# A change to a kernel

A Trainium2 kernel in raw Bass. Each change is traced through the code before it is run; then its result is given, and at the end why.

## The inputs

From the reference program:

~~~python
kernel_name = 'mk_vit_tower_cls_d2_tok_img1024_r4_51289d'
~~~

The reference program's inputs, by name, type and shape:

~~~text
x: float32 [4, 1, 512, 256]
cls_tok: float32 [1, 1, 256]
L0_tok_w_qkv: float32 [768, 256]
L0_tok_b_qkv: float32 [768]
L0_tok_w_out: float32 [256, 256]
L0_tok_b_out: float32 [256]
L0_attn_wq_w: float32 [256, 256]
L0_attn_wq_b: float32 [256]
L0_attn_wk_w: float32 [256, 256]
L0_attn_wk_b: float32 [256]
L0_attn_wv_w: float32 [256, 256]
L0_attn_wv_b: float32 [256]
L0_attn_wo_w: float32 [256, 256]
L0_attn_wo_b: float32 [256]
L0_ffn_moe_router: float32 [256, 8]
L0_ffn_moe_w13: float32 [8, 256, 1024]
L0_ffn_moe_w2: float32 [8, 512, 256]
L1_attn_Wq: float32 [256, 256]
L1_attn_bq: float32 [256]
L1_attn_Wk: float32 [256, 256]
L1_attn_bk: float32 [256]
L1_attn_Wv: float32 [256, 256]
L1_attn_bv: float32 [256]
L1_attn_Wo: float32 [256, 256]
L1_attn_bo: float32 [256]
L1_ffn_gate_wi: float32 [256, 1024]
L1_ffn_gate_bi: float32 [1024]
L1_ffn_gate_wo: float32 [1024, 256]
L1_ffn_gate_bo: float32 [256]
L1_ffn_exp_wi: float32 [8, 256, 1024]
L1_ffn_exp_bi: float32 [8, 1024]
L1_ffn_exp_wo: float32 [8, 1024, 256]
L1_ffn_exp_bo: float32 [8, 256]
~~~

## The kernel

This version passes the check below. Parts that the changes do not touch are left out, as marked.

~~~python
from contextlib import ExitStack, contextmanager
from itertools import groupby
import numpy as np
import concourse.bass as bass
from concourse import mybir
F32 = mybir.dt.float32
BF16 = mybir.dt.bfloat16
U32 = mybir.dt.uint32
I32 = mybir.dt.int32
ALU = mybir.AluOpType
ACT = mybir.ActivationFunctionType
AX_X = mybir.AxisListType.X
P = 128
B = 4
S = 512
D = 256
DC = D // P
NH = 16
HD = D // NH
NQ = S // P
NT = B * NQ
G = 4
HG = NH // G
STRIP = 32
SPLIT = 3
Q_ORDER = (2, 1, 0, 0, 0, 1)
K_ORDER = (0, 0, 0, 1, 2, 1)
PARTS = len(Q_ORDER)
NLOADS = len(list(groupby(Q_ORDER))) + len(list(groupby(K_ORDER))) + 1
E = 8
EPS = 1e-5
MASKED = -1e30
TAKEN = -3e38
K_TOP = 32
# ... lines 35 to 45 left out
EARLY = 3
FINISH_AFTER = 4
class Chip:
# ... lines 49 to 61 left out
        for dst, src in pairs:
            eng.dma_start(dst, src).then_inc(self.fetched, 16)
        self.fetches += len(pairs)
    def sbuf(self, stack, name, shape, dt):
        return stack.enter_context(self.nc.sbuf_tensor(name, shape, dt))
    def psum(self, stack, name, shape, dt=F32):
        return stack.enter_context(self.nc.psum_tensor(name, shape, dt))
    def sem(self, stack, name):
        sem = self.nc.alloc_semaphore(name)
        if stack is not self.stack:
            self.stage_sems.append(sem)
        return sem
def constants(c):
    nc = c.nc
    c.ident = c.sbuf(c.stack, "ident", [P, P], F32)
    c.ident_bf = c.sbuf(c.stack, "ident_bf", [P, P], BF16)
    c.mask_qk = c.sbuf(c.stack, "mask_qk", [P, P], BF16)
    c.mask_kq = c.sbuf(c.stack, "mask_kq", [P, P], BF16)
    c.pick_cls = c.sbuf(c.stack, "pick_cls", [B, B, P], F32)
    c.before = c.sbuf(c.stack, "before", [P, P], BF16)
# ... lines 82 to 88 left out
    with c.stage() as st:
        filled = c.sem(st, "const_filled")
        with nc.Block() as block:
            @block.gpsimd
            def _(pool):
# ... lines 94 to 104 left out
                pool.affine_select(out=c.mask_kq[:, :], in_=c.mask_kq[:, :], compare_op=ALU.is_ge, fill=MASKED,
                                   base=0, pattern=[[1, P]], channel_multiplier=-1).then_inc(filled, 1)
# ... lines 107 to 111 left out
                pool.memset(c.before[:, :], 1.0).then_inc(filled, 1)
# ... lines 113 to 118 left out
                pool.iota(c.steps[:, :], pattern=[[P, NT + 1]], base=0, channel_multiplier=0,
                          allow_small_or_imprecise_dtypes=True).then_inc(filled, 1)
                pool.wait_ge(filled, 17)
                pool.affine_select(out=c.before[:, :], in_=c.before[:, :], compare_op=ALU.is_gt, fill=0.0,
                                   base=0, pattern=[[1, P]], channel_multiplier=-1).then_inc(filled, 1)
                pool.affine_select(out=c.valid[:, NT:NT + 1], in_=c.valid[:, NT:NT + 1], compare_op=ALU.is_ge,
                                   fill=0.0, base=B - 1, pattern=[[0, 1]], channel_multiplier=-1).then_inc(filled, 1)
                pool.wait_ge(filled, 19)
def load_step(sp, c, b, g, q, k, v, loaded):
    heads = slice(g * HG, g * HG + HG)
    for dst, parts, order in ((q, c.qd[b], Q_ORDER), (k, c.kd[k.shape[2]][b], K_ORDER)):
        at = 0
        for part, run in groupby(order):
            n = len(list(run))
            src = parts[part:part + 1, :, heads, :]
            if n > 1:
                src = src.broadcast_to([n, HD, HG, dst.shape[2]])
# ... lines 136 to 145 stand in the diff
        hi = c.sbuf(st, f"{tag}_hi", [P, 4, S + 1], BF16)
        mid = c.sbuf(st, f"{tag}_mid", [P, 4, S + 1], BF16)
# ... lines 148 to 153 stand in the diff
            plain = c.sbuf(st, f"{tag}_plain", [P, 2, S], F32)
        ps = c.psum(st, f"{tag}_ps", [P, 2, S])
        ps_rot = c.psum(st, f"{tag}_ps_rot", [P, 2, S])
        ps_v = c.psum(st, f"{tag}_ps_v", [P, 2, S])
        ps_c = c.psum(st, f"{tag}_ps_c", [P, 2, S])
# ... lines 159 to 165 left out
        rest_ok = c.sem(st, f"{tag}_rest_ok")
        mid_ok = c.sem(st, f"{tag}_mid_ok")
        lo_ok = c.sem(st, f"{tag}_lo_ok")
        stored = [c.sem(st, f"{tag}_stored{i}") for i in range(4)]
# ... lines 170 to 175 stand in the diff
        block = st.enter_context(nc.Block())
        def span(k):
            return slice(0 if cls and k // 2 == 1 else 1, S + 1)
        @block.sync
        def _(sp):
            for i in range(4):
                sp.sem_inc(stored[i], 16)
            for b in range(B):
                for k in range(4):
                    which, gg = k // 2, k % 2
                    dst = (c.qd, c.kd[S + 1 if cls else S])[which]
                    for part, (tile, ok, free) in enumerate(((hi, hi_ok, 0), (mid, mid_ok, 0), (lo, lo_ok, 2))):
                        sp.wait_ge(ok, b * 4 + (k + 1 + free))
# ... lines 189 to 198 stand in the diff
        def _(pe):
            pe.wait_ge(c.fetched, fetched)
            if cls:
# ... lines 202 to 209 left out
            for b in range(B):
                for k in range(4):
                    which, gg = k // 2, k % 2
                    pe.wait_ge(full_ok, b * 4 + (k + 1))
                    for ch in range(DC):
                        mm = pe.matmul(ps[:, k % 2, :], w[:, ch, which * D + gg * P:which * D + gg * P + P],
                                       c.xt[:, ch, b, 1:S + 1], start=ch == 0, stop=ch == DC - 1)
                    if rope:
                        at = (3 + which) * D + gg * P
# ... lines 219 to 228 left out
        def _(dve):
# ... lines 230 to 235 left out
            if cls:
                dve.wait_ge(cls_mm, 1)
                for gg in range(DC):
                    dve.tensor_scalar(kcls[:, gg, :], ps_c[:, 0, gg * B:gg * B + B], qkb[:, gg, 1:2], None,
# ... lines 240 to 245 stand in the diff
                dve.wait_ge(tables, 2)
            per_image = 4 * turns + (2 if cls else 0)
            def split(b, k):
# ... lines 249 to 251 left out
                dve.tensor_tensor(rest[:, k % 2, span(k)], full[:, k % 2, span(k)], hi[:, k, span(k)],
                                  ALU.subtract).then_inc(rest_ok, 1)
                n = b * NQ + k
                dve.wait_ge(v_mm, n + 1)
                dve.tensor_tensor(va[:, bass.ds(n, 1), :, 0:HD].rearrange("p a h d -> p (a h) d"),
                                  ps_v[:, k % 2, 0:D].rearrange("p (h d) -> p h d", d=HD),
                                  vb[:, :].rearrange("p (h d) -> p h d", d=HD), ALU.add).then_inc(v_ok, 1)
            def image(b, before):
                done = 0
                for k in range(4):
# ... lines 262 to 265 left out
                    if cls and which == 1:
                        dve.tensor_copy(full[:, k % 2, 0:1], kcls[:, gg, bass.ds(b, 1)]).then_inc(turn_ok, 1)
                        done += 1
                    if rope:
                        dve.scalar_tensor_tensor(out=plain[:, k % 2, :], in0=ps[:, k % 2, :],
                                                 scalar=qkb[:, gg, which:which + 1], in1=cos[:, which, :],
                                                 op0=ALU.add, op1=ALU.mult).then_inc(turn_ok, 1)
# ... lines 273 to 293 left out
        def _(act):
            def second_part(b, k):
                act.wait_ge(rest_ok, b * 4 + (k + 3))
                act.activation(mid[:, k, span(k)], rest[:, k % 2, span(k)], ACT.Copy).then_inc(mid_ok, 1)
            def image(b, before):
                for k in range(4):
                    act.wait_ge(full_ok, b * 4 + (k + 3))
                    act.wait_ge(stored[k], b * step_stores + 16)
                    act.activation(hi[:, k, span(k)], full[:, k % 2, span(k)], ACT.Copy).then_inc(hi_ok, 1)
                    if k:
                        second_part(b, k - 1)
                    elif before:
                        second_part(b - 1, 3)
            image(0, False)
            with act.Fori(1, B) as b:
                image(b, True)
            second_part(B - 1, 3)
        @block.gpsimd
        def _(pool):
# ... lines 313 to 318 stand in the diff
                    pool.tensor_tensor(lo[:, k, span(k)], rest[:, k % 2, span(k)], mid[:, k, span(k)],
                                       ALU.subtract).then_inc(lo_ok, 1)
def attend(c, tag, causal, clear=False, fetch=()):
    nc = c.nc
    k0 = 1 if causal else 0
    units = NQ * HG
    plan = FIRST_PASS[causal]
    with c.stage() as st:
        qs = [c.sbuf(st, f"{tag}_qs{i}", [P, HG, S], BF16) for i in range(G)]
        ks = [c.sbuf(st, f"{tag}_ks{i}", [P, HG, S + k0], BF16) for i in range(G)]
        vs = [c.sbuf(st, f"{tag}_vs{i}", [P, NQ, P], F32) for i in range(G)]
        et = c.sbuf(st, f"{tag}_et", [P, 2, HG, S], F32)
        pv_rows = c.sbuf(st, f"{tag}_pv_rows", [P, S], F32)
        rowmax = c.sbuf(st, f"{tag}_rowmax", [P, 2, units], F32)
        top = c.sbuf(st, f"{tag}_top", [P, units], F32)
        cls_raw = c.sbuf(st, f"{tag}_cls_raw", [P, units], F32)
# ... lines 335 to 337 left out
        p_cls = c.sbuf(st, f"{tag}_p_cls", [P, 2, units], F32)
        v_cls = c.sbuf(st, f"{tag}_v_cls", [P, B, D], F32)
        cls_part = c.sbuf(st, f"{tag}_cls_part", [P, NQ, HG, HD], F32)
        raw = c.sbuf(st, f"{tag}_raw", [P, NQ, HG, HD], F32)
        den = c.sbuf(st, f"{tag}_den", [P, units], F32)
        rden = c.sbuf(st, f"{tag}_rden", [P, units], F32)
        ps_st = c.psum(st, f"{tag}_ps_st", [P, HG, S])
        ps_s = c.psum(st, f"{tag}_ps_s", [P, 2, S])
        ps_pv = c.psum(st, f"{tag}_ps_pv", [P, S])
# ... lines 347 to 349 left out
        loaded = [c.sem(st, f"{tag}_loaded{i}") for i in range(G)]
        ready = c.sem(st, f"{tag}_ready")
        vcls_mm = c.sem(st, f"{tag}_vcls_mm")
        cls_row = c.sem(st, f"{tag}_cls_row")
        s_mm = c.sem(st, f"{tag}_s_mm")
        max_ok = c.sem(st, f"{tag}_max_ok")
        neg_chain = c.sem(st, f"{tag}_neg_chain")
        fin_chain = c.sem(st, f"{tag}_fin_chain")
        vcls_ok = c.sem(st, f"{tag}_vcls_ok")
        neg_ok = c.sem(st, f"{tag}_neg_ok")
# ... lines 360 to 366 left out
        pv_mm = c.sem(st, f"{tag}_pv_mm")
        pv_out = c.sem(st, f"{tag}_pv_out")
        bt_mm = c.sem(st, f"{tag}_bt_mm")
        fin_ok = c.sem(st, f"{tag}_fin_ok")
        block = st.enter_context(nc.Block())
        def keys(qt):
            return (qt + 1) * P if causal else S
        def q_from(kt):
            return kt * P if causal else 0
        def over_steps(eng, step):
            step(0, 0, False, True, True)
            with eng.Fori(0, B - 1) as b:
                for g in range(1, G + 1):
                    step(b, g, True, True, True)
            for g in range(1, G):
                step(B - 1, g, True, g + 1 < G, g + 2 < G)
# ... lines 383 to 442 left out
            def values(b, g, kt):
                pe.wait_ge(exp_ok, b * (G * 8) + (g * 8 + 2 * kt + 4))
                if kt == 0:
                    pe.wait_ge(fin_ok, b * G + (g + 1))
                for h in range(HG):
                    mm = pe.matmul(ps_pv[h * STRIP:h * STRIP + STRIP, q_from(kt):],
                                   vs[g % G][:, kt, h * STRIP:h * STRIP + STRIP],
                                   et[:, kt % 2, h, q_from(kt):], start=kt == 0, stop=kt == NQ - 1)
                mm.then_inc(pv_mm, 1)
# ... lines 452 to 458 left out
                def scores(n):
                    if more:
                        score_units(b, g + 1, range(ahead[0], ahead[0] + n))
                    ahead[0] += n
# ... lines 463 to 512 left out
            def step(b, g, before, more, more2):
                for kt in range(NQ):
                    act.wait_ge(pv_mm, b * (G * NQ) + (g * NQ + kt + 1))
                    for pr in range(2):
                        act.wait_ge(st_mm, b * (G * 8) + (g * 8 + 2 * kt + pr + 1))
                        act.activation(et[:, kt % 2, 2 * pr:2 * pr + 2, q_from(kt):],
                                       ps_st[:, 2 * pr:2 * pr + 2, q_from(kt):], ACT.Exp).then_inc(exp_ok, 1)
                act.wait_ge(pv_mm, b * (G * NQ) + (g * NQ + NQ + 2))
                act.activation(pv_rows[:, :], ps_pv[:, :], ACT.Copy).then_inc(pv_out, 1)
                if more:
                    neg_copy(b, g + 1)
                if more and causal:
                    cls_exp(b, g + 1)
# ... lines 526 to 533 left out
        def _(dve):
# ... lines 535 to 542 left out
            def negate(b, g):
                base = b * (G * n_neg) + g * n_neg
                dve.wait_ge(max_ok, b * (G * units) + (g * units + units + 2))
                src = rowmax[:, g % 2, :]
                if causal:
                    dve.wait_ge(cls_mm, b * G + (g + 1))
                    dve.tensor_copy(cls_raw[:, :], ps_cls[:, 0:units]).then_inc(neg_chain, 1)
                    dve.wait_ge(neg_chain, base + 1)
                    dve.tensor_tensor(top[:, :], src, cls_raw[:, :], ALU.max).then_inc(neg_chain, 1)
                    dve.wait_ge(neg_chain, base + 2)
                    src = top[:, :]
                dve.tensor_scalar(neg[:, :, 0], src, -1.0, None, ALU.mult).then_inc(neg_chain, 1)
                dve.wait_ge(neg_chain, base + (3 if causal else 1))
                dve.scalar_tensor_tensor(out=neg[:, :, 1], in0=src, scalar=-1.0, in1=neg[:, :, 0],
                                         op0=ALU.mult, op1=ALU.subtract).then_inc(neg_ok, 1)
                if causal:
                    dve.wait_ge(neg_ok, b * G + (g + 2))
                    dve.tensor_tensor(neg_sum[:, :], neg[:, :, 0], neg[:, :, 1], ALU.add).then_inc(neg_chain, 1)
                    dve.wait_ge(neg_chain, base + 4)
                    dve.wait_ge(pcls_ok, b * G + (g + 1))
                    dve.tensor_tensor(cls_score[:, :], cls_raw[:, :], neg_sum[:, :], ALU.add
                                      ).then_inc(sc_ok, 1)
# ... lines 565 to 599 left out
            def step(b, g, before, more, more2):
                if more:
                    maxima(b, g + 1, range(EARLY, EARLY + FINISH_AFTER))
                if before:
                    finish(b, g - 1)
                if more:
                    maxima(b, g + 1, range(EARLY + FINISH_AFTER, units))
                    negate(b, g + 1)
                if more2:
                    maxima(b, g + 2, range(EARLY - 1))
                if more:
                    neg_copy(b, g + 1)
                if more2:
                    maxima(b, g + 2, range(EARLY - 1, EARLY))
            dve.memset(neg[:, :, :], 0.0).then_inc(ready, 1)
            for i in range(2):
                dve.memset(ks[i][PARTS * HD:P, :, :], 1.0).then_inc(ready, 1)
            dve.wait_ge(ready, G + 1)
            dve.sem_inc(max_ok, 2)
            dve.sem_inc(pv_mm, 2)
            dve.sem_inc(fin_ok, 1)
            dve.sem_inc(neg_ok, 1)
            dve.sem_inc(pcls_ok, 1)
            if causal:
                dve.wait_ge(vcls_mm, 1)
                dve.tensor_copy(v_cls[:, :, :], ps_st[:, :, 0:D]).then_inc(vcls_ok, 1)
                dve.tensor_copy(c.ctx[0:B, NT, :], c.vcls[:, :]).then_inc(cls_row, 1)
            maxima(0, 0, range(units))
            negate(0, 0)
            maxima(0, 1, range(EARLY - 1))
            neg_copy(0, 0)
# ... lines 631 to 919 stand in the diff
    tiles = NT + (1 if cls else 0)
    with c.stage() as st:
        wo = c.sbuf(st, f"{tag}_wo", [P, DC, D], F32)
# ... lines 923 to 930 left out
        xn = keep if keep is not None else c.sbuf(st, f"{tag}_xn", [P, n_all, D], F32)
        ps_t = c.psum(st, f"{tag}_ps_t", [P, 2, S])
        ps_o = c.psum(st, f"{tag}_ps_o", [P, 2, S])
        ps_x = c.psum(st, f"{tag}_ps_x", [P, 2, S])
        w_in = c.sem(st, f"{tag}_wo_in")
        t_mm = c.sem(st, f"{tag}_t_mm")
        t_out = c.sem(st, f"{tag}_t_out")
# ... lines 938 to 958 left out
            def turn(n):
                r = rows(n)
                if n >= 2:
                    pe.wait_ge(t_out, n - 1)
                for ch in range(DC):
                    mm = pe.transpose(ps_t[:, n % 2, ch * P:ch * P + r], c.ctx[0:r, n, ch * P:ch * P + P],
                                      c.ident[0:r, 0:r])
                mm.then_inc(t_mm, 1)
# ... lines 967 to 1064 left out
        both = c.sbuf(st, f"{tag}_both", [P, n_all, E], BF16)
        base = c.sbuf(st, f"{tag}_base", [P, n_all + 1, E], F32)
        begin = c.sbuf(st, f"{tag}_begin", [P, E + 1], F32)
        tiles = c.sbuf(st, f"{tag}_tiles", [P, E], F32)
# ... lines 1069 to 1071 left out
        mine = c.sbuf(st, f"{tag}_mine", [P, 2, n_all, E], F32)
        at = c.sbuf(st, f"{tag}_at", [P, 2, n_all], F32)
# ... lines 1074 to 1155 left out
        rows = c.sbuf(st, f"{tag}_rows", [P, 2, D], F32)
# ... lines 1157 to 1346 left out
        rows = c.sbuf(st, f"{tag}_rows", [P, 2, D], F32)
# ... lines 1348 to 1839 left out
def norm(c, tag, fetch):
    nc = c.nc
    with c.stage() as st:
# ... lines 1843 to 1847 left out
        ps_t = c.psum(st, f"{tag}_ps_xt", [P, 2, S])
# ... lines 1849 to 1854 left out
        t_mm = c.sem(st, f"{tag}_xt_mm")
        t_out = c.sem(st, f"{tag}_xt_out")
# ... lines 1857 to 1876 left out
        def _(pe):
            for n in range(NT + 1):
# ... lines 1879 to 1885 left out
                mm.then_inc(t_mm, 1)
        @block.scalar
        def _(act):
            act.wait_ge(aggr_ok, NT + 1)
            act.wait_ge(eps_ok, 1)
            act.activation(rstd[:, :], mv[:, :, 1], ACT.Sqrt, bias=eps[:, 0:1]).then_inc(std_ok, 1)
            for n in range(NT + 1):
                act.wait_ge(t_mm, n + 1)
                src = ps_t[:, n % 2, 0:DC * P].rearrange("p (c t) -> p c t", c=DC)
                if n < NT:
                    at = 1 + (n % NQ) * P
                    act.activation(c.xt[:, :, n // NQ, at:at + P], src, ACT.Copy).then_inc(t_out, 1)
                else:
                    act.activation(c.xt[:, :, :, 0], src[:, :, 0:B], ACT.Copy).then_inc(t_out, 1)
# ... lines 1900 to 1905 left out
def program(nc, a, out):
    with ExitStack() as stack:
        c = Chip(nc, stack)
        c.qd = nc.dram_tensor("q_parts", [B, SPLIT, HD, NH, S], BF16, kind="Internal").ap()
# ... lines 1910 to 1915 stand in the diff
        c.h = c.sbuf(stack, "h", [P, NT + 1, D], F32)
        c.vcls = c.sbuf(stack, "vcls", [B, D], F32)
        c.row = c.sbuf(stack, "row", [P, 2, NT + 1], U32)
# ... lines 1919 to 1922 left out
        c.ctx = c.sbuf(stack, "ctx", [P, NT + 1, D], F32)
        with ExitStack() as wide:
# ... lines 1925 to 1929 left out
            load_patches(c, a["x_t"], a["cls"], get_tok)
            project(c, "tok", *w_tok, cls=False)
# ... lines 1932 to 1986 left out
    scale = np.float32(2500.0) ** (np.float32(2.0) * np.arange(half, dtype=np.float32) / np.float32(HD))
# ... lines 1988 to 2019 left out
~~~

## The check

Each version is built for the chip and then run in the instruction-level simulator with its race detector on. The run must end, and the outputs must be finite and agree with the reference within bounds. A version can fail by a data race, a semaphore race, a deadlock, NaN or inf, wrong values, a read of memory that it has not written, or a refusal by the build. The simulator fills memory that was never written with NaN and refuses most reads of bytes that still belong to an earlier tile.

## Change 1, to the kernel above

~~~diff
--- before.py
+++ after.py
@@ -136,10 +136,12 @@
             sp.dma_start(dst[at * HD:(at + n) * HD, :, :], src.rearrange("i d h t -> (i d) h t") if n == 1 else src
                          ).then_inc(loaded, 16)
             at += n
-    sp.dma_start(v[:, :, :], c.vd[b, g]).then_inc(loaded, 16)
+    if v is not None:
+        sp.dma_start(v[:, :, :], c.vd[b, g]).then_inc(loaded, 16)
 def project(c, tag, w, qkb, vb, cls, rope=None):
     nc = c.nc
     turns = 2 if rope else 0
+    by_position = cls and not rope
     with c.stage() as st:
         full = c.sbuf(st, f"{tag}_full", [P, 2, S + 1], F32)
         rest = c.sbuf(st, f"{tag}_rest", [P, 2, S + 1], F32)
@@ -148,6 +150,7 @@
         lo = c.sbuf(st, f"{tag}_lo", [P, 4, S + 1], BF16)
         kcls = c.sbuf(st, f"{tag}_kcls", [P, DC, B], F32)
         va = c.sbuf(st, f"{tag}_va", [P, NT, NH, STRIP], F32)
+        vc = c.sbuf(st, f"{tag}_vc", [B, NH, STRIP], F32)
         if rope:
             cos, sin = rope
             turned = c.sbuf(st, f"{tag}_turned", [P, 2, S], F32)
@@ -170,6 +173,8 @@
         v_mm = c.sem(st, f"{tag}_v_mm")
         v_ok = c.sem(st, f"{tag}_v_ok")
         v_ones = c.sem(st, f"{tag}_v_ones")
+        vc_ones = c.sem(st, f"{tag}_vc_ones")
+        vc_ok = c.sem(st, f"{tag}_vc_ok")
         v_out = c.sem(st, f"{tag}_v_out")
         step_stores = 16 * SPLIT
         fetched = 16 * c.fetches
@@ -189,10 +194,21 @@
                         sp.dma_start(dst[b, part, :, gg * 8:gg * 8 + 8, :].rearrange("d h t -> h d t"),
                                      tile[:, k, span(k)]).then_inc(stored[k], 16)
                 sp.wait_ge(v_ok, 2 + (b + 1) * NQ)
-                for g in range(G):
-                    sp.dma_start(c.vd[b, g], va[:, b * NQ:b * NQ + NQ, g * HG:g * HG + HG, :].rearrange(
-                        "p n h s -> p n (h s)")).then_inc(v_out, 16)
-            sp.wait_ge(v_out, 16 * G * B)
+                if by_position:
+                    rows = va[:, b * NQ:b * NQ + NQ, :, :].rearrange("p n (g h) s -> p n g (h s)", g=G)
+                    sp.dma_start(c.vp[b, :, 0:1, 1:, :].rearrange("g p n w -> p n g w"), rows[P - 1:P]
+                                 ).then_inc(v_out, 16)
+                    for g in range(G):
+                        sp.dma_start(c.vp[b, g, 1:, 0:NQ, :], rows[0:P - 1, :, g, :]).then_inc(v_out, 16)
+                else:
+                    for g in range(G):
+                        sp.dma_start(c.vd[b, g], va[:, b * NQ:b * NQ + NQ, g * HG:g * HG + HG, :].rearrange(
+                            "p n h s -> p n (h s)")).then_inc(v_out, 16)
+            if by_position:
+                sp.wait_ge(vc_ok, 1)
+                sp.dma_start(c.vp[:, :, 0, 0, :], vc[:, :, :].rearrange("b (g h) s -> b g (h s)", g=G)
+                             ).then_inc(v_out, 16)
+            sp.wait_ge(v_out, 16 * (G * B + (B + 1 if by_position else 0)))
             for i in range(4):
                 sp.wait_ge(stored[i], 16 + B * step_stores)
         @block.tensor
@@ -240,6 +256,9 @@
                                       ALU.add).then_inc(cls_done, 1)
                 dve.tensor_tensor(c.vcls[:, :], ps_c[0:B, 1, 0:D], vb[0:B, :], ALU.add).then_inc(cls_done, 1)
                 dve.wait_ge(cls_done, DC + 1)
+            if by_position:
+                dve.wait_ge(vc_ones, 2)
+                dve.tensor_copy(vc[:, :, 0:HD], c.vcls[:, :].rearrange("b (h d) -> b h d", d=HD)).then_inc(vc_ok, 1)
             if rope:
                 dve.tensor_scalar(cos[:, 0, :], cos[:, 0, :], QSCALE, None, ALU.mult).then_inc(tables, 1)
                 dve.tensor_scalar(sin[:, 0, :], sin[:, 0, :], QSCALE, None, ALU.mult).then_inc(tables, 1)
@@ -313,6 +332,10 @@
             pool.memset(va[:, :, :, :], 0.0).then_inc(v_ones, 1)
             pool.wait_ge(v_ones, 1)
             pool.memset(va[:, :, :, HD:HD + 1], 1.0).then_inc(v_ones, 1)
+            if by_position:
+                pool.memset(vc[:, :, :], 0.0).then_inc(vc_ones, 1)
+                pool.wait_ge(vc_ones, 1)
+                pool.memset(vc[:, :, HD:HD + 1], 1.0).then_inc(vc_ones, 1)
             with pool.Fori(0, B) as b:
                 for k in range(4):
                     pool.wait_ge(mid_ok, b * 4 + (k + 1))
@@ -631,289 +654,290 @@
             maxima(0, 1, range(EARLY - 1, EARLY))
             over_steps(dve, step)
             finish(B - 1, G - 1)
+def load_by_position(sp, c, b, g, v, loaded):
+    sp.dma_start(v[:, 0:NQ, :], c.vp[b, g, :, 0:NQ, :]).then_inc(loaded, 16)
+    sp.dma_start(v[0:1, NQ:, :], c.vp[b, g, 0:1, NQ:, :]).then_inc(loaded, 16)
 def attend_top(c, tag):
     nc = c.nc
-    units = NQ * HG
-    pairs = units // 2
-    rounds = K_TOP // 8
-    ops = 2 * rounds
+    QS = STRIP
+    per_step = S // QS
+    units = B * G * per_step
+    blocks = units // 4
     WIDE = S + 1
+    SLOTS = 4
+    KEPT = 8
     with c.stage() as st:
         qs = [c.sbuf(st, f"{tag}_qs{i}", [P, HG, S], BF16) for i in range(2)]
         ks = [c.sbuf(st, f"{tag}_ks{i}", [P, HG, WIDE], BF16) for i in range(2)]
-        vs = [c.sbuf(st, f"{tag}_vs{i}", [P, NQ, P], F32) for i in range(2)]
-        largest = c.sbuf(st, f"{tag}_largest", [P, 4, rounds, 8], F32)
-        raw = c.sbuf(st, f"{tag}_raw", [P, 4, WIDE], F32)
+        vs = [c.sbuf(st, f"{tag}_vs{i}", [P, NQ + 1, P], F32) for i in range(2)]
+        raw8 = c.sbuf(st, f"{tag}_raw8", [P, 4, 8], F32)
+        neg_max = c.sbuf(st, f"{tag}_neg_max", [P, 4], F32)
+        e8 = c.sbuf(st, f"{tag}_e8", [P, 4, 8], F32)
+        next8 = c.sbuf(st, f"{tag}_next8", [P, 2, 3, 8], F32)
+        e = c.sbuf(st, f"{tag}_e", [P, KEPT, WIDE], F32)
         left = c.sbuf(st, f"{tag}_left", [P, 4, WIDE], F32)
-        neg_max = c.sbuf(st, f"{tag}_neg_max", [P, 4], F32)
-        e_all = c.sbuf(st, f"{tag}_e_all", [P, 4, WIDE], F32)
-        e_left = c.sbuf(st, f"{tag}_e_left", [P, 2, WIDE], F32)
-        prob = c.sbuf(st, f"{tag}_prob", [P, 2, HG, WIDE], F32)
-        prob_t = c.sbuf(st, f"{tag}_prob_t", [P, 2, HG, S], F32)
+        prob_t = c.sbuf(st, f"{tag}_prob_t", [P, 2, NQ, HG, P], F32)
+        tail_t = c.sbuf(st, f"{tag}_tail_t", [1, 2, P], F32)
         pv_rows = c.sbuf(st, f"{tag}_pv_rows", [P, P], F32)
-        back = c.sbuf(st, f"{tag}_back", [P, HG, STRIP], F32)
-        v_cls = c.sbuf(st, f"{tag}_v_cls", [P, B, D], F32)
-        cls_part = c.sbuf(st, f"{tag}_cls_part", [P, HG, HD], F32)
-        den = c.sbuf(st, f"{tag}_den", [P, NT, NH], F32)
+        ctx = c.sbuf(st, f"{tag}_raw_ctx", [P, NT, NH, HD + 1], F32)
         rden = c.sbuf(st, f"{tag}_rden", [P, NT, NH], F32)
-        ps_s = c.psum(st, f"{tag}_ps_s", [P, 2, 2 * S])
+        ps = c.psum(st, f"{tag}_ps_s", [P, (SLOTS + 1) * S])
         ps_t = c.psum(st, f"{tag}_ps_pt", [P, 2, S])
-        ps_pv = c.psum(st, f"{tag}_ps_pv", [P, S])
-        ps_back = c.psum(st, f"{tag}_ps_back", [P, S])
+        ps_o = c.psum(st, f"{tag}_ps_pv", [P, S])
+        ps_pv, ps_back, ps_tail = ps_o[:, 0:P], ps_o[:, P:2 * P], ps_o[0:1, 2 * P:3 * P]
         loaded = [c.sem(st, f"{tag}_loaded{i}") for i in range(2)]
-        vcls_mm = c.sem(st, f"{tag}_vcls_mm")
-        vcls_ok = c.sem(st, f"{tag}_vcls_ok")
+        masks_ok = c.sem(st, f"{tag}_masks_ok")
         s_mm = c.sem(st, f"{tag}_s_mm")
-        raw_ok = c.sem(st, f"{tag}_raw_ok")
+        max_ok = c.sem(st, f"{tag}_max_ok")
+        neg_ok = c.sem(st, f"{tag}_neg_ok")
+        e_ok = c.sem(st, f"{tag}_e_ok")
+        e8_ok = c.sem(st, f"{tag}_e8_ok")
         pick = c.sem(st, f"{tag}_pick")
-        neg_ok = c.sem(st, f"{tag}_neg_ok")
-        all_ok = c.sem(st, f"{tag}_all_ok")
         left_ok = c.sem(st, f"{tag}_left_ok")
+        pad_ok = c.sem(st, f"{tag}_pad_ok")
         prob_ok = c.sem(st, f"{tag}_prob_ok")
-        t_mm = c.sem(st, f"{tag}_pt_mm")
-        t_out = c.sem(st, f"{tag}_pt_out")
+        t_mm = c.sem(st, f"{tag}_prob_mm")
+        t_out = c.sem(st, f"{tag}_prob_out")
+        tail_ok = c.sem(st, f"{tag}_tail_ok")
         pv_mm = c.sem(st, f"{tag}_pv_mm")
         pv_out = c.sem(st, f"{tag}_pv_out")
         bt_mm = c.sem(st, f"{tag}_bt_mm")
         back_ok = c.sem(st, f"{tag}_back_ok")
-        part_ok = c.sem(st, f"{tag}_part_ok")
-        fin_ok = c.sem(st, f"{tag}_fin_ok")
-        scale_ok = c.sem(st, f"{tag}_scale_ok")
+        den_ok = c.sem(st, f"{tag}_den_ok")
+        ctx_ok = c.sem(st, f"{tag}_ctx_ok")
         block = st.enter_context(nc.Block())
-        def keys(qt):
-            return (qt + 1) * P
-        def row(i, qt):
-            return ps_s[:, i, S - 1:S + keys(qt)]
-        def unit(b, g, u):
-            return b * (G * units) + (g * units + u)
-        def group(b, g, qt):
-            return b * (G * NQ) + (g * NQ + qt)
-        def picked(b, g, k, j, i):
-            return b * (G * pairs * 2 * ops) + ((g * pairs + k) * 2 * ops + 2 * j + i + 1 + 4 * ops)
-        def ahead(do, b, g, k, more):
-            if k + 2 < pairs:
-                do(b, g, k + 2)
-            elif more:
-                do(b, g + 1, k + 2 - pairs)
-        def with_before(b, g, before):
-            for k in range(pairs):
-                yield k, ((b, g, k - 1) if k else (b, g - 1, pairs - 1) if before else None)
-        def over_steps(eng, step):
-            step(0, 0, False, True)
-            with eng.Fori(0, B - 1) as b:
-                for g in range(1, G + 1):
-                    step(b, g, True, True)
-            for g in range(1, G):
-                step(B - 1, g, True, g + 1 < G)
+        def at(U):
+            return U // per_step, U % per_step
+        def keys(U):
+            return 1 + QS * (U % per_step + 1)
+        def bank(U):
+            return (U % SLOTS + U % SLOTS // (SLOTS - 1)) * S
+        def row(U):
+            return ps[:, bank(U) - 1:bank(U) + S] if keys(U) > S else ps[:, bank(U):bank(U) + keys(U)]
+        def chunks(U):
+            return U % per_step // 4 + 1
         @block.sync
         def _(sp):
             for s in range(B * G):
                 b, g = s // G, s % G
                 if s >= 2:
-                    sp.wait_ge(pv_mm, 2 + NQ * (s - 1))
-                load_step(sp, c, b, g, qs[s % 2], ks[s % 2], vs[s % 2], loaded[s % 2])
+                    sp.wait_ge(pv_mm, NQ * (s - 1))
+                load_step(sp, c, b, g, qs[s % 2], ks[s % 2], None, loaded[s % 2])
+                load_by_position(sp, c, b, g, vs[s % 2], loaded[s % 2])
         @block.tensor
         def _(pe):
-            def score_pair(b, g, k):
-                q, kk = qs[g % 2], ks[g % 2]
-                qt = 2 * k // HG
-                if k == 0:
-                    pe.wait_ge(loaded[g % 2], b * (32 * NLOADS) + 16 * NLOADS * (g // 2 + 1))
-                for i in range(2):
-                    h = (2 * k + i) % HG
-                    pe.wait_ge(raw_ok, unit(b, g, 2 * k + i + 1))
-                    lhs = q[0:PARTS * HD, h, qt * P:qt * P + P]
-                    pe.matmul(ps_s[:, i, S - 1:S], lhs, kk[0:PARTS * HD, h, 0:1], start=True, stop=True)
-                    pe.matmul(ps_s[:, i, S:S + keys(qt)], lhs, kk[0:PARTS * HD, h, 1:1 + keys(qt)],
-                              start=True, stop=False)
-                    pe.matmul(ps_s[:, i, S + qt * P:S + qt * P + P], c.ident_bf[:, :], c.mask_qk[:, :],
-                              start=False, stop=True).then_inc(s_mm, 1)
-            def turn_pair(b, g, k):
-                qt = 2 * k // HG
-                for i in range(2):
-                    u = 2 * k + i
-                    pe.wait_ge(prob_ok, unit(b, g, u + 5))
-                    pe.wait_ge(t_out, unit(b, g, u + 1))
-                    for ch in range(qt + 1):
-                        mm = pe.transpose(ps_t[:, i, ch * P:ch * P + P],
-                                          prob[:, qt % 2, u % HG, 1 + ch * P:1 + ch * P + P], c.ident[:, :])
-                    mm.then_inc(t_mm, 1)
-            def values(b, g, qt):
-                pe.wait_ge(t_out, unit(b, g, qt * HG + HG + 2))
-                for ch in range(qt + 1):
-                    for h in range(HG):
-                        mm = pe.matmul(ps_pv[h * STRIP:h * STRIP + STRIP, 0:P],
-                                       vs[g % 2][:, ch, h * STRIP:h * STRIP + STRIP],
-                                       prob_t[:, qt % 2, h, ch * P:ch * P + P], start=ch == 0, stop=ch == qt)
+            def scores(U):
+                s, j = at(U)
+                q, k = qs[s % 2], ks[s % 2]
+                own = keys(U) - QS
+                base = bank(U)
+                if j == 0:
+                    pe.wait_ge(loaded[s % 2], 16 * (NLOADS + 1) * (s // 2 + 1))
+                if U >= SLOTS:
+                    pe.wait_ge(e_ok, U - SLOTS + 1)
+                for h in range(HG):
+                    lanes = slice(QS * h, QS * h + QS)
+                    mine = slice(QS * j, QS * j + QS)
+                    first = 0
+                    if own + QS > S:
+                        pe.matmul(ps[lanes, base - 1:base], q[0:PARTS * HD, h, mine], k[0:PARTS * HD, h, 0:1],
+                                  start=True, stop=True)
+                        first = 1
+                    pe.matmul(ps[lanes, base:base + own - first], q[0:PARTS * HD, h, mine],
+                              k[0:PARTS * HD, h, first:own], start=True, stop=True)
+                    mm = pe.matmul(ps[lanes, base + own - first:base + own - first + QS], q[:, h, mine],
+                                   k[:, h, own:own + QS], start=True, stop=True)
+                mm.then_inc(s_mm, 1)
+            def turn(U):
+                s, j = at(U)
+                J = j // 4
+                pe.wait_ge(pad_ok, U + 1)
+                pe.wait_ge(prob_ok, U + 1)
+                if U >= 2:
+                    pe.wait_ge(t_out, U - 1)
+                if j % 4 == 3:
+                    if U >= 4:
+                        pe.wait_ge(back_ok, U // 4)
+                    pe.transpose(ps_tail, e[:, U % KEPT, P * (J + 1):P * (J + 1) + 1], c.ident[:, :])
+                for ch in range(J + 1):
+                    mm = pe.transpose(ps_t[:, U % 2, ch * P:ch * P + P], e[:, U % KEPT, ch * P:ch * P + P],
+                                      c.ident[:, :])
+                mm.then_inc(t_mm, 1)
+            def values(n):
+                s, J = n // NQ, n % NQ
+                v = vs[s % 2]
+                pe.wait_ge(t_out, 4 * n + 4)
+                pe.wait_ge(tail_ok, n + 1)
+                for h in range(HG):
+                    lanes = slice(QS * h, QS * h + QS)
+                    for ch in range(J + 1):
+                        pe.matmul(ps_pv[lanes, :], v[:, ch, lanes], prob_t[:, n % 2, ch, h, :],
+                                  start=ch == 0, stop=False)
+                    mm = pe.matmul(ps_pv[lanes, P - QS:P], v[0:1, J + 1, lanes], tail_t[:, n % 2, lanes],
+                                   start=False, stop=True)
                 mm.then_inc(pv_mm, 1)
-                pe.wait_ge(pv_out, group(b, g, qt + 1))
-                pe.transpose(ps_back[:, 0:P], pv_rows[:, :], c.ident[:, :]).then_inc(bt_mm, 1)
-            def use(b, g, k):
-                turn_pair(b, g, k)
-                if 2 * k % HG == HG - 2:
-                    values(b, g, 2 * k // HG)
-            def step(b, g, before, more):
-                for k, last in with_before(b, g, before):
-                    ahead(score_pair, b, g, k, more)
-                    if last:
-                        use(*last)
-            for b in range(B):
-                mm = pe.matmul(ps_s[:, b // 2, b % 2 * S:b % 2 * S + D], c.pick_cls[:, b, :], c.vcls[:, :],
-                               start=True, stop=True)
-            mm.then_inc(vcls_mm, 1)
-            pe.wait_ge(vcls_ok, 2)
-            score_pair(0, 0, 0)
-            score_pair(0, 0, 1)
-            over_steps(pe, step)
-            use(B - 1, G - 1, pairs - 1)
+                pe.wait_ge(pv_out, n + 1)
+                pe.transpose(ps_back, pv_rows[:, :], c.ident[:, :]).then_inc(bt_mm, 1)
+            def use(U):
+                turn(U)
+                if U % 4 == 3:
+                    values(U // 4)
+            pe.wait_ge(masks_ok, 2 + 2 * HG)
+            for U in range(4):
+                scores(U)
+            for U in range(4, units, 2):
+                scores(U)
+                if U >= 6:
+                    use(U - 6)
+                    use(U - 5)
+                scores(U + 1)
+            for U in range(units - 6, units):
+                use(U)
         @block.scalar
         def _(act):
-            def copy_pair(b, g, k):
-                qt = 2 * k // HG
-                for i in range(2):
-                    act.wait_ge(s_mm, unit(b, g, 2 * k + i + 1))
-                    act.wait_ge(pick, picked(b, g, k, 1, i) - 4 * ops)
-                    act.wait_ge(all_ok, unit(b, g, 2 * k + i + 1))
-                    act.activation(raw[:, 2 * (k % 2) + i, 0:1 + keys(qt)], row(i, qt), ACT.Copy
-                                   ).then_inc(raw_ok, 1)
-            def use(b, g, k):
-                qt = 2 * k // HG
-                w = 1 + keys(qt)
-                for i in range(2):
-                    u = 2 * k + i
-                    act.wait_ge(t_mm, unit(b, g, u + 9))
-                    act.wait_ge(pv_mm, group(b, g, qt + 1))
-                    act.activation(prob_t[:, qt % 2, u % HG, 0:w - 1], ps_t[:, i, 0:w - 1], ACT.Copy
-                                   ).then_inc(t_out, 1)
-                if 2 * k % HG == HG - 2:
-                    act.wait_ge(pv_mm, group(b, g, qt + 3))
-                    act.activation(pv_rows[:, :], ps_pv[:, 0:P], ACT.Copy).then_inc(pv_out, 1)
-                    act.wait_ge(bt_mm, group(b, g, qt + 1))
-                    act.wait_ge(fin_ok, group(b, g, qt + 1))
-                    act.activation(back[:, :, :], ps_back[:, 0:P].rearrange("p (h s) -> p h s", s=STRIP),
-                                   ACT.Copy).then_inc(back_ok, 1)
-            def step(b, g, before, more):
-                for k, last in with_before(b, g, before):
-                    qt = 2 * k // HG
-                    w = 1 + keys(qt)
-                    for i in range(2):
-                        u, j = 2 * k + i, 2 * (k % 2) + i
-                        act.wait_ge(neg_ok, unit(b, g, u + 5))
-                        act.wait_ge(prob_ok, unit(b, g, u + 1))
-                        act.activation(e_all[:, j, 0:w], raw[:, j, 0:w], ACT.Exp, bias=neg_max[:, j:j + 1]
-                                       ).then_inc(all_ok, 1)
-                    ahead(copy_pair, b, g, k, more)
-                    for i in range(2):
-                        u, j = 2 * k + i, 2 * (k % 2) + i
-                        act.wait_ge(pick, picked(b, g, k, ops - 1, i))
-                        act.wait_ge(prob_ok, unit(b, g, u + 3))
-                        act.activation(e_left[:, i, 0:w], left[:, j, 0:w], ACT.Exp, bias=neg_max[:, j:j + 1]
-                                       ).then_inc(left_ok, 1)
-                    if last:
-                        use(*last)
-            act.sem_inc(raw_ok, 2)
-            act.sem_inc(all_ok, 4)
-            act.sem_inc(left_ok, 4)
-            act.sem_inc(t_out, 2)
-            act.wait_ge(vcls_ok, 2)
-            copy_pair(0, 0, 0)
-            copy_pair(0, 0, 1)
-            over_steps(act, step)
-            use(B - 1, G - 1, pairs - 1)
+            def expo(U):
+                if U >= KEPT:
+                    act.wait_ge(t_mm, U - KEPT + 1)
+                act.wait_ge(neg_ok, U + 1)
+                act.activation(e[:, U % KEPT, 0:keys(U)], row(U), ACT.Exp, bias=neg_max[:, U % 4:U % 4 + 1]
+                               ).then_inc(e_ok, 1)
+                act.activation(e8[:, U % 4, :], raw8[:, U % 4, :], ACT.Exp, bias=neg_max[:, U % 4:U % 4 + 1]
+                               ).then_inc(e8_ok, 1)
+            def turned(U):
+                s, j = at(U)
+                J, n = j // 4, U // 4
+                act.wait_ge(t_mm, U + 1)
+                if n >= 2:
+                    act.wait_ge(pv_mm, n - 1)
+                if j % 4 == 3:
+                    act.activation(tail_t[:, n % 2, :], ps_tail, ACT.Copy).then_inc(tail_ok, 1)
+                act.activation(prob_t[:, n % 2, 0:J + 1, :, QS * (j % 4):QS * (j % 4) + QS],
+                               ps_t[:, U % 2, 0:P * (J + 1)].rearrange("p (c h q) -> p c h q", h=HG, q=QS),
+                               ACT.Copy).then_inc(t_out, 1)
+            def returned(n):
+                s, J = n // NQ, n % NQ
+                b, g = s // G, s % G
+                act.wait_ge(pv_mm, n + 1)
+                if n:
+                    act.wait_ge(bt_mm, n)
+                act.activation(pv_rows[:, :], ps_pv, ACT.Copy).then_inc(pv_out, 1)
+                act.wait_ge(bt_mm, n + 1)
+                act.activation(ctx[:, b * NQ + J, g * HG:g * HG + HG, :],
+                               ps_back.rearrange("p (h s) -> p h s", s=STRIP)[:, :, 0:HD + 1], ACT.Copy
+                               ).then_inc(back_ok, 1)
+            def use(U):
+                turned(U)
+                if U % 4 == 3:
+                    returned(U // 4)
+            expo(0)
+            expo(1)
+            for U in range(2, units, 2):
+                expo(U)
+                expo(U + 1)
+                if U >= 4:
+                    use(U - 4)
+                    use(U - 3)
+            for U in range(units - 4, units):
+                use(U)
         @block.gpsimd
         def _(pool):
-            def use(b, g, k):
-                qt = 2 * k // HG
-                w = 1 + keys(qt)
-                for i in range(2):
-                    u = 2 * k + i
-                    pool.wait_ge(left_ok, unit(b, g, u + 5))
-                    pool.wait_ge(t_mm, unit(b, g, u + 1))
-                    pool.wait_ge(fin_ok, group(b, g, qt + 1))
-                    pool.tensor_tensor(prob[:, qt % 2, u % HG, 0:w], e_all[:, 2 * (k % 2) + i, 0:w],
-                                       e_left[:, i, 0:w], ALU.subtract).then_inc(prob_ok, 1)
-            def finish(b, g, qt):
-                p_cls = prob[:, qt % 2, :, 0:1]
-                image, columns = b + g // G, slice(g % G * HG * HD, (g % G + 1) * HG * HD)
-                n = image * NQ + qt
-                pool.wait_ge(prob_ok, unit(b, g, qt * HG + HG + 4))
-                pool.nop(nofuse=True)
-                pool.tensor_tensor(cls_part[:, :, :], p_cls.broadcast_to([P, HG, HD]),
-                                   v_cls[:, bass.ds(image, 1), columns].rearrange("p a (h d) -> p (a h) d", d=HD),
-                                   ALU.mult).then_inc(part_ok, 1)
-                pool.wait_ge(back_ok, group(b, g, qt + 1))
-                pool.wait_ge(part_ok, 2 * group(b, g, qt) + 1)
-                pool.nop(nofuse=True)
-                pool.tensor_tensor(den[:, bass.ds(n, 1), g % G * HG:g % G * HG + HG].rearrange("p a h -> p (a h)"),
-                                   back[:, :, HD], prob[:, qt % 2, :, 0], ALU.add).then_inc(part_ok, 1)
-                pool.wait_ge(part_ok, 2 * group(b, g, qt) + 2)
-                pool.nop(nofuse=True)
-                pool.tensor_tensor(c.ctx[:, bass.ds(n, 1), columns].rearrange("p a (h d) -> p (a h) d", d=HD),
-                                   back[:, :, 0:HD], cls_part[:, :, :], ALU.add).then_inc(fin_ok, 1)
-            def step(b, g, before, more):
-                for k, last in with_before(b, g, before):
-                    for i in range(2):
-                        u, j = 2 * k + i, 2 * (k % 2) + i
-                        pool.wait_ge(pick, picked(b, g, k, 0, i))
-                        pool.wait_ge(left_ok, unit(b, g, u + 1))
-                        pool.nop(nofuse=True)
-                        pool.tensor_scalar(neg_max[:, j:j + 1], largest[:, j, 0, 0:1], -1.0, None, ALU.mult
-                                           ).then_inc(neg_ok, 1)
-                    if last:
-                        if last[2] % 2 == 0 and (before or k > 1):
-                            finish(*((last[0], last[1], last[2] // 2 - 1) if last[2] else
-                                     (last[0], last[1] - 1, NQ - 1)))
-                        use(*last)
-            pool.sem_inc(prob_ok, 4)
-            pool.sem_inc(fin_ok, 1)
-            pool.wait_ge(vcls_ok, 2)
-            over_steps(pool, step)
-            use(B - 1, G - 1, pairs - 1)
-            finish(B - 1, G - 1, NQ - 1)
+            def negate(U):
+                pool.wait_ge(max_ok, U + 1)
+                if U >= 4:
+                    pool.wait_ge(e8_ok, U - 3)
+                pool.tensor_scalar(neg_max[:, U % 4:U % 4 + 1], raw8[:, U % 4, 0:1], -1.0, None, ALU.mult
+                                   ).then_inc(neg_ok, 1)
+            def pad(U):
+                if U >= KEPT:
+                    pool.wait_ge(t_mm, U - KEPT + 1)
+                if keys(U) < P * chunks(U):
+                    pool.memset(e[:, U % KEPT, keys(U):P * chunks(U)], 0.0).then_inc(pad_ok, 1)
+                else:
+                    pool.sem_inc(pad_ok, 1)
+            def subtract(U):
+                w = keys(U)
+                pool.wait_ge(left_ok, U + 1)
+                pool.tensor_tensor(e[:, U % KEPT, 0:w], e[:, U % KEPT, 0:w], left[:, U % 4, 0:w], ALU.subtract
+                                   ).then_inc(prob_ok, 1)
+            def scale(b):
+                pool.wait_ge(den_ok, b + 1)
+                for n in range(b * NQ, b * NQ + NQ):
+                    pool.tensor_tensor(c.ctx[:, n, :].rearrange("p (h d) -> p h d", d=HD), ctx[:, n, :, 0:HD],
+                                       rden[:, n, :].rearrange("p (h a) -> p h a", a=1).broadcast_to([P, NH, HD]),
+                                       ALU.mult).then_inc(ctx_ok, 1)
+            for U in range(4):
+                pad(U)
+            negate(0)
+            negate(1)
+            for U in range(2, units, 2):
+                if U >= 4:
+                    subtract(U - 4)
+                    subtract(U - 3)
+                negate(U)
+                negate(U + 1)
+                if U + 2 < units:
+                    pad(U + 2)
+                    pad(U + 3)
+                if U % (units // B) == 8 and U > 8:
+                    scale(U // (units // B) - 1)
+            for U in range(units - 4, units):
+                subtract(U)
+            scale(B - 1)
         @block.vector
         def _(dve):
-            def step(b, g):
-                for k in range(pairs):
-                    qt = 2 * k // HG
-                    w = 1 + keys(qt)
-                    for j in range(ops):
-                        for i in range(2):
-                            u, at = 2 * k + i, 2 * (k % 2) + i
-                            src = raw[:, at, 0:w] if j < 2 else left[:, at, 0:w]
-                            if j == 0:
-                                dve.wait_ge(raw_ok, unit(b, g, u + 3))
-                                dve.wait_ge(pick, picked(b, g, k, ops - 1, i) - 4 * ops)
-                                dve.wait_ge(neg_ok, unit(b, g, u + 1))
-                            else:
-                                dve.wait_ge(pick, picked(b, g, k, j - 1, i))
-                            if j == 1:
-                                dve.wait_ge(left_ok, unit(b, g, u + 1))
-                            dve.nop(nofuse=True)
-                            if j % 2 == 0:
-                                ins = dve.max(largest[:, at, j // 2, :], src)
-                            else:
-                                ins = dve.match_replace(left[:, at, 0:w], largest[:, at, j // 2, :], src, TAKEN)
-                            ins.then_inc(pick, 1)
-            dve.sem_inc(pick, 4 * ops)
-            dve.sem_inc(neg_ok, 4)
-            dve.sem_inc(t_mm, 8)
-            dve.sem_inc(pv_mm, 2)
-            dve.wait_ge(vcls_mm, 1)
+            def largest(U):
+                dve.wait_ge(s_mm, U + 1)
+                dve.max(raw8[:, U % 4, :], row(U)).then_inc(max_ok, 1)
+            def take_first(U):
+                w = keys(U)
+                dve.wait_ge(e_ok, U + 1)
+                dve.wait_ge(e8_ok, U + 1)
+                if U >= 4:
+                    dve.wait_ge(prob_ok, U - 3)
+                dve.match_replace(left[:, U % 4, 0:w], e8[:, U % 4, :], e[:, U % KEPT, 0:w], 0.0).then_inc(pick, 1)
+            def find(U, step):
+                dve.wait_ge(pick, U // 2 * 12 + 2 * (step - 1) + 1 + U % 2)
+                dve.max(next8[:, U % 2, step // 2, :], left[:, U % 4, 0:keys(U)]).then_inc(pick, 1)
+            def take(U, step):
+                w = keys(U)
+                dve.wait_ge(pick, U // 2 * 12 + 2 * (step - 1) + 1 + U % 2)
+                ins = dve.match_replace(left[:, U % 4, 0:w], next8[:, U % 2, step // 2 - 1, :], left[:, U % 4, 0:w], 0.0)
+                ins.then_inc(left_ok if step == 6 else pick, 1)
+            def denominators(b):
+                dve.wait_ge(back_ok, NQ * G * (b + 1))
+                tiles = slice(b * NQ, b * NQ + NQ)
+                dve.reciprocal(rden[:, tiles, :], ctx[:, tiles, :, HD]).then_inc(den_ok, 1)
             for i in range(2):
-                dve.tensor_copy(v_cls[:, 2 * i:2 * i + 2, :], ps_s[:, i, :].rearrange("p (a n) -> p a n", a=2)[:, :, 0:D]
-                                ).then_inc(vcls_ok, 1)
-            dve.tensor_copy(c.ctx[0:B, NT, :], c.vcls[:, :]).then_inc(scale_ok, 1)
-            with dve.Fori(0, B) as b:
-                for g in range(G):
-                    step(b, g)
-            dve.wait_ge(fin_ok, 1 + B * G * NQ)
-            dve.reciprocal(rden[:, :, :], den[:, :, :]).then_inc(scale_ok, 1)
-            dve.wait_ge(scale_ok, 2)
-            for n in range(NT):
-                ctx_n = c.ctx[:, n, :].rearrange("p (h d) -> p h d", d=HD)
-                dve.tensor_tensor(ctx_n, ctx_n,
-                                  rden[:, n, :].rearrange("p (h a) -> p h a", a=1).broadcast_to([P, NH, HD]),
-                                  ALU.mult).then_inc(scale_ok, 1)
+                dve.tensor_copy(qs[i][PARTS * HD:P, :, :].rearrange("p h (a t) -> p (h a) t", t=QS),
+                                c.ident_bf[PARTS * HD:P, PARTS * HD:P].rearrange("p (a t) -> p a t", a=1).broadcast_to(
+                                    [QS, HG * per_step, QS])).then_inc(masks_ok, 1)
+                for h in range(HG):
+                    dve.tensor_copy(ks[i][PARTS * HD:P, h, 1:].rearrange("p (a t) -> p a t", t=QS),
+                                    c.mask_qk[PARTS * HD:P, PARTS * HD:P].rearrange("p (a t) -> p a t", a=1
+                                                                                    ).broadcast_to([QS, per_step, QS])
+                                    ).then_inc(masks_ok, 1)
+            dve.tensor_copy(c.ctx[0:B, NT, :], c.vcls[:, :]).then_inc(masks_ok, 1)
+            largest(0)
+            largest(1)
+            for U in range(0, units, 2):
+                pair = (U, U + 1)
+                for u in pair:
+                    take_first(u)
+                for u in pair:
+                    find(u, 1)
+                if U + 2 < units:
+                    largest(U + 2)
+                    largest(U + 3)
+                for step in (2, 4):
+                    for u in pair:
+                        take(u, step)
+                    for u in pair:
+                        find(u, step + 1)
+                for u in pair:
+                    take(u, 6)
+                if U % (units // B) == 6 and U > 6:
+                    denominators(U // (units // B) - 1)
+            denominators(B - 1)
 def attend_out(c, tag, wo_dram, bo_dram, residual, cls, keep=None, fetch=()):
     nc = c.nc
     n_all = NT + 1
@@ -1910,6 +1934,7 @@
         c.kd = {w: nc.dram_tensor(f"k{w}_parts", [B, SPLIT, HD, NH, w], BF16, kind="Internal").ap()
                 for w in (S, S + 1)}
         c.vd = nc.dram_tensor("v_rows", [B, G, P, NQ, P], F32, kind="Internal").ap()
+        c.vp = nc.dram_tensor("v_by_position", [B, G, P, NQ + 1, P], F32, kind="Internal").ap()
         c.xs = {t: nc.dram_tensor(f"{t}_xs", [TILES * P, D], F32, kind="Internal").ap() for t in ("moe", "last")}
         c.ys = {t: nc.dram_tensor(f"{t}_ys", [TILES * P, D], F32, kind="Internal").ap() for t in ("moe", "last")}
         constants(c)
~~~

### Trace

1. Hunks in order. `load_step`: the `v` load becomes optional. `project`: `by_position = cls and not rope`, tile `vc` [4,16,32] F32, semaphores `vc_ones`, `vc_ok`; V rows go to DRAM `c.vp` shifted by one position; the class row is stored separately. DVE copies `c.vcls` into `vc`; Pool fills `vc`. `attend_top` is rewritten: units of 32 queries × 4 heads, PSUM `ps` (5 banks), `ps_t` (2), `ps_o` (1), an 8-slot `e`, and masks placed in the spare rows of `qs` and `ks`. `program`: DRAM `v_by_position`.

2. V stores. `va` partition p, tile n holds token n*128+p, at position n*128+p+1. `rows[0:P-1]` goes to `vp[b,g,1:,0:NQ]`, which is correct. `rows[P-1:P]` goes to `vp[b,:,0:1,1:,:]`: token n*128+127 is position (n+1)*128, partition 0, chunk n+1. The destination rearrangement gives [1,4,G,128], and `rows[P-1:P]` is [1,4,G,128]. The class row goes to `[:, :, 0, 0, :]`, [B,G,128], from `vc` [4,4,128]. Stores per image are 1+4=5; over four images 20, plus 1 gives 21. The wait is 16*(16+5)=336=16*21, so it matches. `vp` partitions 1.. of chunk NQ are never written, and `load_by_position` reads only partition 0 of that chunk.

3. `vc` ordering. Pool's second memset waits for `vc_ones` 1; DVE waits for 2 and for `cls_done` DC+1 before `tensor_copy(vc[:, :, 0:HD])`; SP waits for `vc_ok` 1. Column HD=16 is 1.0 and the rest 0. Closed.

4. PSUM. `ps` takes 5*512 fp32 = 5 banks, `ps_t` 2, `ps_o` 1: 8 in all. `bank(U)`: U%4 = 0,1,2 give 0,1,2; 3 gives 3+1=4. Only j=15 has keys 513 > 512, and j=15 means U%16=15, slot 3, bank 4, so `bank-1` is the last column of bank 3, otherwise unused. The first matmul writes one column in bank 3, and the others write bank 4.

5. Score matmuls, j=0: keys=33, own=1. The first matmul covers k 0:1 over rows 0:96; the second covers q[:, ...] and k[:, 1:33] over 128 rows. For j=15: own=481, first=1, `ps[base:base+480]`, then `base+480:base+512`. These stay in bank 4. Each matmul has `start=True, stop=True` on disjoint columns in one quadrant. Clearing the bits without accumulating is harmless. Output lanes 32h.. are column tiles; rows 0:96 or 0:128 start at partition 0. A 96-row contraction begins at 0, and all four column tiles use the same rows, so no row tile differs.

6. Masks. `qs` rows 96..127 hold `ident_bf[96:, 96:]` repeated per 32 queries: row r, column t = δ. `ks` rows, columns 1.., hold `mask_qk[96:,96:]`. The product for query t, key column x is mask_qk[t,x]; position own+x = 1+32j+x is token 32j+x, so the mask is causal. `mask_qk` as a query-row mask is the one the earlier code also fed through `ident_bf`. The output views are [32, 64, 32] and [32,16,32], with matching broadcasts. Both operands start at partition 96. Does rearranging `"p h (a t) -> p (h a) t"` hold? HG*S is contiguous, so yes. `masks_ok` counts 2*(1+4)=10 = `2 + 2*HG`; the ctx copy makes 11. Could the wait for 10 be met by a different set of increments? The DVE queue completes in order, and the eleventh is the last issued, yet it could only count early if the engine finished it out of order; the strict FIFO of VectorE closes that.

7. `qs`/`ks` loads. `load_step` writes rows 0:96 by dma, disjoint from the mask rows. Each step increments `loaded` by NLOADS-1 for q and k. `Q_ORDER` groups: 2,1,0,1 = 4; `K_ORDER`: 0,1,2,1 = 4; plus 1 gives NLOADS=9. Q and k give 8 loads and V two, so 10 = NLOADS+1. PE's wait 160*(s//2+1) matches. Could the next step's loads fill the count? SP waits for `pv_mm >= 4(s-1)`, which is after all values of step s-2. PE's scores for step s-2 precede those in queue order.

8. SP's reuse for s=2: `pv_mm` 4, meaning n=0..3 done. PE reaches scores(32) needing the step 2 load, in the iteration U=32, where use(26), use(27) come after scores(32). values(3) belongs to use(15), executed at U=20. So the load is issued long before. No deadlock.

9. PE/ACT/DVE/Pool cycle. PE scores U=4 needs `e_ok` 1: expo(0), needing `neg_ok` 1: negate(0), needing `max_ok` 1: largest(0). Scores(5) needs expo(1). At U=6, scores(6) needs expo(2), needing largest(2), in DVE's loop U=0 after find(.,1), which needs take_first(0): `e_ok` 1, `e8_ok` 1. Fine. Then use(0) needs `prob_ok` 1: subtract(0), Pool at U=4, preceded by negate(2),(3), pad(4),(5); `left_ok` comes from DVE's loop U=0. Fine.

10. Next, ACT at U=4: expo(4), expo(5), then turned(0), needing `t_mm` 1 from PE at U=6. PE before that needs scores(6): `e_ok` 3, expo(2), done. Expo(4) needs negate(4): Pool after subtract(0),(1), and `max_ok` 5 from largest(4) in DVE U=2, needing s_mm 5. Fine. At U=8: expo(8) needs `t_mm` 1; pad(8) runs at Pool U=6, needing `t_mm` 1. PE U=8 has scores(8) needing `e_ok` 5, then use(2),(3), scores(9). values(0) at use(3) needs `t_out` 4: ACT turned(2),(3) after U=6's expo(6),(7), needing negate(6): Pool U=6 after subtract(2),(3). `s_mm` 8 comes from scores(7) at PE U=6 after use(1): turned by `prob_ok` 2. Fine.

11. Middle trip U=16: denominators are guarded at U=22 by `U % 16 == 6 and U > 6`: denominators(0) needs `back_ok` 16.12. Step 11 used the wrong period. `units` is 4*4*16=256, so `units // B` is 64 and the first denominators run at U=70. `back_ok` 16 comes from `returned(15)` in ACT's U=66 trip, which needs PE's use(63) at U=68; that needs `e_ok` 65 only. Pool's scale(0) at U=72 follows. No cycle.

13. Middle trip, general U. `expo(U)` needs turn(U-8), done in PE trip U-2, which depends on subtract(U-8) and turned(U-10), both earlier. PE's values in trip U needs turned(U-5), ACT trip U-2, which needs scores(U-1), PE trip U-2. Pool's pad(U+3) needs turn(U-5), PE trip U, behind scores(U) with `e_ok` U-3. The tails (PE's last 6, ACT's and Pool's last 4) drain similarly.

14. DVE's `pick` count: per pair 2 take_first + 2 each of find 1, take 2, find 3, take 4, find 5 = 12. find(U,1) waits for 12p+1+i, its own take_first; take 6 waits for 12p+11+i, its find 5. Removals: 8+3*8=32=K_TOP. `e8` goes through the same Exp and bias as `e`, so matches are bit-equal. Rows with fewer than 32 positive keys replace 0.0 by 0.0, harmlessly. `e - left` leaves the top 32.

15. Slot reuse. `left[U%4]`: `prob_ok` U-3. `neg_max`: `e8_ok` U-3. `raw8[U%4]`: largest(U) follows take_first(U-2), which waited for `e8_ok` U-1. `e8`: expo(U) follows `neg_ok` U+1, hence largest(U), hence a find that waited past take_first(U-4). `e`: `t_mm` U-7. `ps` slot: `e_ok` U-3, and DVE's read precedes through `max_ok` and `neg_ok`.

16. `ps_o` is one bank shared by `ps_pv`, `ps_back` and `ps_tail`. The tail transpose waits for `back_ok` n; ACT reads it after `t_mm`; values wait for `tail_ok` n+1; ACT reads `ps_pv` after `pv_mm`; the back transpose waits for `pv_out`; ACT reads after `bt_mm`. PE and ACT strictly alternate, so a bank conflict is excluded. Could a transpose's clearing of bits spoil an accumulation? None is open at that point.

17. Values. `prob_t[..., ch, h, :]` gathers four units; `pad` zeroes keys(U) to 128*chunks (unit 0: 33..127). The last key, column 128(J+1), belongs only to j%4==3 and goes through `tail_t`, K=1, to `P-QS:P`, accumulating on bits set by ch=0. The ones column gives the denominator in `ctx[..., HD]`, class included.

18. `pad_ok`: pad(3) is a bare `pool.sem_inc` right after pad(2)'s memset. Could it count before that memset ends, letting PE's `wait_ge(pad_ok, 3)` pass early? On the chip a sequencer increment right after an unwaited instruction is not a completion signal; the Trainium skill's PSUM page says so. The data stays protected: PE also waits for `prob_ok` 3 from subtract(2), later on Pool, and each Q7 core finishes its share of the memset before its share of the subtraction. Thus the bytes are ordered.

19. Space: `e` 16416, `prob_t` 16384, `ctx` 17408, the rest no larger than before; removed `raw`, `e_all`, `e_left`, `prob` offset this. Whether the only `cls`, non-rope project precedes `attend_top` lies in lines left out.

20. Weighing: counts, shapes, banks and reuse close. The riskiest new access is PE's transpose of the padded columns of `e`; `pe.wait_ge(prob_ok, U + 1)` closes it behind the bare increment. The forecast is a pass, with the semaphore count on `pad_ok` as the main remaining risk.

Verdict before the run: it passes the check (chance of passing: 66 in 100).

### Result

The version passed the check. It also gave the right result on a Trainium2 chip.

## Why change 1 passed

A near version failed with a data race:

~~~text
PsumBankConflict: PSUM bank conflict (core 0): PE WRITE(top_ps_s) and the earlier DVE READ(top_ps_s) both use PSUM bank 0, partitions 0-31, and nothing orders them: the earlier instruction is DVE instruction #1581 and engine PE is only synchronized with DVE instructions through #1575.
Prior Instruction I-19174 : DVE Max wait:S[top_s_mm]>=16 out=[dt.float32@top_raw8_set+24:[[32, 128], [1, 8]]] in=[dt.float32@top_ps_s_set+511:[[2048, 128], [1, 513]]]  update:S[top_max_ok]++1
[cut]
~~~

From that version to this one (the hunks that bear on the fault; 6 others are left out):

~~~diff
--- before.py
+++ after.py
@@ -665,5 +665,5 @@
     blocks = units // 4
     WIDE = S + 1
-    SLOTS = 3
+    SLOTS = 4
     KEPT = 8
     with c.stage() as st:
@@ -682,9 +682,8 @@
         ctx = c.sbuf(st, f"{tag}_raw_ctx", [P, NT, NH, HD + 1], F32)
         rden = c.sbuf(st, f"{tag}_rden", [P, NT, NH], F32)
-        ps = c.psum(st, f"{tag}_ps_s", [P, (1 + SLOTS) * S])
+        ps = c.psum(st, f"{tag}_ps_s", [P, (SLOTS + 1) * S])
         ps_t = c.psum(st, f"{tag}_ps_pt", [P, 2, S])
-        ps_pv = c.psum(st, f"{tag}_ps_pv", [P, 2, P])
-        ps_back = ps[:, 0:P]
-        ps_tail = ps[0:1, P:2 * P]
+        ps_o = c.psum(st, f"{tag}_ps_pv", [P, S])
+        ps_pv, ps_back, ps_tail = ps_o[:, 0:P], ps_o[:, P:2 * P], ps_o[0:1, 2 * P:3 * P]
         loaded = [c.sem(st, f"{tag}_loaded{i}") for i in range(2)]
         masks_ok = c.sem(st, f"{tag}_masks_ok")
@@ -712,7 +711,8 @@
         def keys(U):
             return 1 + QS * (U % per_step + 1)
+        def bank(U):
+            return (U % SLOTS + U % SLOTS // (SLOTS - 1)) * S
         def row(U):
-            base = (1 + U % SLOTS) * S
-            return ps[:, base - 1:base + S] if keys(U) > S else ps[:, base:base + keys(U)]
+            return ps[:, bank(U) - 1:bank(U) + S] if keys(U) > S else ps[:, bank(U):bank(U) + keys(U)]
         def chunks(U):
             return U % per_step // 4 + 1
@@ -731,5 +731,5 @@
                 q, k = qs[s % 2], ks[s % 2]
                 own = keys(U) - QS
-                base = (1 + U % SLOTS) * S
+                base = bank(U)
                 if j == 0:
                     pe.wait_ge(loaded[s % 2], 16 * (NLOADS + 1) * (s // 2 + 1))
@@ -758,5 +758,5 @@
                 if j % 4 == 3:
                     if U >= 4:
-                        pe.wait_ge(tail_ok, U // 4)
+                        pe.wait_ge(back_ok, U // 4)
                     pe.transpose(ps_tail, e[:, U % KEPT, P * (J + 1):P * (J + 1) + 1], c.ident[:, :])
                 for ch in range(J + 1):
~~~

The easiest place to break is the 513-key unit. For `U % 16 == 15`, `row(U)` is `ps[:, bank(U) - 1:bank(U) + S]`, so one read covers a whole bank and the last column of the bank below.

In the near version `base = (1 + U % SLOTS) * S` with `SLOTS = 3` puts U=15 at column 512, so `dve.max` reads from column 511, in bank 0. The message shows exactly this read: `top_ps_s_set+511`, 513 long, after `S[top_s_mm]>=16`. Bank 0 also held `ps_back = ps[:, 0:P]` and `ps_tail = ps[0:1, P:2 * P]`. The PE write that the message reports waited for nothing that follows that read. The printed part of the message does not name the PE instruction; the tail transpose of U=11 is likely. That the columns differ does not help: the PSUM page and the message both judge by bank and quadrant.

Here `bank(U)` sends slot 3 to bank 4, leaving bank 3 for the edge column alone. The next writes there, by scores(19) in bank 4 and scores(31) in bank 3, wait for `pe.wait_ge(e_ok, U - SLOTS + 1)`, that is 16 and 28. Expo(15) gives 16, after `neg_ok` and `max_ok`, so after DVE's read.

The tail and back areas moved to `ps_o`, where `pe.wait_ge(back_ok, U // 4)` holds the tail transpose until ACT has read the previous block.

The trace in hindsight. The forecast was right. Steps 4, 15 and 16 decided it: bank 3's edge column, slot reuse, and the alternation on `ps_o`.

False steps:
- Step 11, "guarded at U=22 by `U % 16 == 6`": the period is 64 and the first trip is U=70, as its own next lines correct.
- Step 11, "needs `e_ok` 65 only": PE's use(63) also needs `pad_ok` 64, `prob_ok` 64, `t_out` 62 and `back_ok` 15, which come from earlier trips. Its values(15) needs `t_out` 64, `tail_ok` 16 and `pv_out` 16 from ACT's own U=66 trip, which ACT gives as `t_mm` 64 and `pv_mm` 16 arrive, so no cycle follows.
- Step 19, "the rest no larger than before": each `vs` grew from 2048 to 2560 bytes, and `next8` and others are new.

Step 20 called the padded columns riskiest; the near run points to the shared bank. The result settles step 18's doubt: the checker did not object to `pad_ok`. Step 6's `mask_qk` fill rested on left-out lines.

To carry over. When a PSUM access runs one column past its bank, list everything else placed in the neighbouring bank, and check that each other engine's access there in the same quadrant is ordered by a semaphore or a barrier, even for disjoint columns.
